# A change to a kernel

A Trainium2 kernel in Tile. Each change is traced through the code before it is run; then its result is given, and at the end why.

## The inputs

The reference program's inputs, by name, type and shape:

~~~text
L0_attn_x: float32 [32, 256, 128]
L0_attn_Wkqv: float32 [16, 128, 264]
L0_attn_bkqv: float32 [16, 264]
L0_attn_Wp: float32 [128, 128]
L0_attn_bp: float32 [128]
L0_ffn_gate_w: float32 [16, 128]
L0_ffn_e_bias: float32 [16]
L0_ffn_gate_proj: float32 [16, 64, 128]
L0_ffn_up_proj: float32 [16, 64, 128]
L0_ffn_down_proj: float32 [16, 128, 64]
L0_ffn_shared_gate_w: float32 [64, 128]
L0_ffn_shared_up_w: float32 [64, 128]
L0_ffn_shared_down_w: float32 [128, 64]
L1_attn_wq: float32 [128, 128]
L1_attn_wk: float32 [128, 128]
L1_attn_wv: float32 [128, 128]
L1_attn_wo: float32 [128, 128]
L1_ffn_w1: float32 [128, 512]
L1_ffn_b1: float32 [512]
L1_ffn_w2: float32 [512, 128]
L1_ffn_b2: float32 [128]
~~~

## The kernel

This version passes the check below. Parts that the changes do not touch are left out, as marked.

~~~python
import math
from contextlib import ExitStack
import concourse.bass as bass
import concourse.tile as tile
from concourse import mybir
from concourse._compat import with_exitstack
from concourse.masks import make_identity
F32 = mybir.dt.float32
BF16 = mybir.dt.bfloat16
AF = mybir.ActivationFunctionType
ALU = mybir.AluOpType
AX = mybir.AxisListType
PSUM = bass.MemoryType.PSUM
P = 128
B, N, D = 32, 256, 128
T = B * N
TG = 4
GT = TG * P
NG = T // GT
QUAD = 4
EPS = 1e-5
H = 16
DH = D // H
ROWS = 32
HG = P // ROWS
NHG = H // HG
NE, INTER = 16, 64
# ... lines 28 to 32 left out
class Net:
    def __init__(self, ctx, tc, w, out):
# ... lines 35 to 43 left out
        for g in range(NG):
            t = const.tile([P, TG, D], F32, name=f"x{g}")
            eng = nc.sync if g % 2 == 0 else nc.gpsimd
            eng.dma_start(out=t, in_=x[g * GT : (g + 1) * GT, :].rearrange("(t p) d -> p t d", p=P))
            self.xg.append(t)
# ... lines 49 to 58 left out
    def stats(self, pool, quad):
        nc = self.nc
        n = QUAD * TG
        mv = pool.tile([P, n, 2], F32, tag="mv", name=f"mv{quad}")
        for i in range(n):
            st = pool.tile([P, nc.vector.BN_STATS_DIM], F32, tag="st", bufs=4, name=f"st{quad}_{i}")
            nc.vector.bn_stats(st, self.xg[quad * QUAD + i // TG][:, i % TG, :])
            nc.vector.bn_aggr(mv[:, i, :], st)
        rstd = pool.tile([P, n], F32, tag="rstd", name=f"rstd{quad}")
        nc.scalar.activation(rstd, mv[:, :, 1], AF.Sqrt, bias=self.eps)
        nc.vector.reciprocal(rstd, rstd)
        return mv, rstd
    def normed(self, pool, psum, tag, g, mv, rstd, bufs=2):
        nc = self.nc
        xn = pool.tile([P, TG, D], F32, tag="xn", bufs=2, name=f"xn{g}")
        for t in range(TG):
            i = (g % QUAD) * TG + t
# ... lines 76 to 78 left out
        ps = psum.tile([P, GT], F32, tag=tag, name=f"xnT_ps{g}")
        for t in range(TG):
            nc.tensor.transpose(ps[:, t * P : (t + 1) * P], xn[:, t, :], self.ident)
        xT = pool.tile([P, GT], F32, tag="xT", bufs=bufs, name=f"xT{g}")
# ... lines 83 to 86 left out
        ps = psum.tile([P, TG, D], F32, tag=tag, name=f"y_ps{g}")
        for t in range(TG):
            nc.tensor.transpose(ps[:, t, :], yT[:, t * P : (t + 1) * P], self.ident)
        nc.vector.tensor_add(self.xg[g], ps, self.xg[g])
    def value_tiles(self, pool, n):
        nc = self.nc
        tiles = []
        for i in range(2):
            va = pool.tile([P, n, H, ROWS], F32, name=f"va{i}")
            nc.gpsimd.memset(va, 0.0)
            nc.gpsimd.memset(va[:, :, :, DH : DH + 1], 1.0)
            tiles.append(va)
        return tiles
    def causal_attention(self, prep):
        nc, tc = self.nc, self.tc
        scale = 1.0 / math.sqrt(D)
        with (
            tc.tile_pool(name="a0w", bufs=1) as wp,
            tc.tile_pool(name="a0", bufs=2) as pool,
            tc.tile_pool(name="a0ps", bufs=2, space=PSUM) as psum,
        ):
            w_v = wp.tile([P, D], F32, name="w_v")
            m_all = wp.tile([P, H, D], F32, name="m_all")
            m_bias = wp.tile([P, H], F32, name="m_bias")
            c_w = wp.tile([P, H], F32, name="c_w")
            c_0 = wp.tile([P, H], F32, name="c_0")
            bv, bp = self.load_row(wp, "bv"), self.load_row(wp, "bp")
            ones = wp.tile([P, P], F32, name="ones")
            nc.gpsimd.memset(ones, 1.0)
            mask = wp.tile([P, N], F32, name="mask")
            nc.gpsimd.memset(mask, 0.0)
            nc.gpsimd.affine_select(
                out=mask, in_=mask, pattern=[[-1, N]], compare_op=ALU.is_ge,
                fill=MASKED, base=P, channel_multiplier=1,
            )
            vas = self.value_tiles(wp, TG)
            w_p = self.load(wp, "wp")
            halves = []
            for i in range(2):
                half = [
                    pool.tile([P, HG, N], F32, tag=t, bufs=3, name=f"{n}{i}").rearrange("p h (l d) -> p (h l) d", l=2)
                    for t, n in (("p1", "wq"), ("pa", "wk"))
                ]
                for h in range(0, H // 2, HG):
                    for x, n, eng in zip(half, ("wq", "wk"), (nc.scalar, nc.sync)):
                        o = i * H // 2 + h
                        eng.dma_start(out=x[:, h : h + HG], in_=self.w[n][:, o : o + HG])
# ... lines 134 to 143 stand in the diff
            for h in range(H):
                wq, wk = (x[:, h % (H // 2)] for x in halves[h // (H // 2)])
                nc.tensor.matmul(vecs[:, 0, h : h + 1], wk, bq[:, h : h + 1], start=True, stop=True)
                nc.tensor.matmul(vecs[:, 1, h : h + 1], wq, bk[:, h : h + 1], start=True, stop=True)
            bb = wp.tile([P, H], F32, name="bb")
            nc.vector.tensor_mul(bb, bq, bk)
            nc.tensor.matmul(vecs[:, 2], ones, bb, start=True, stop=True)
            nc.vector.tensor_copy(m_bias, vecs[:, 0])
            nc.vector.tensor_copy(c_w, vecs[:, 1])
            nc.vector.tensor_copy(c_0, vecs[:, 2])
            stat = {}
            def statistics(g):
                q = g // QUAD
                if q not in stat:
                    stat[q] = [
                        pool.tile([P, QUAD * TG] + x, F32, tag=n, name=f"{n}{q}") for n, x in (("mv", [2]), ("rstd", []))
                    ]
                for t in range(TG):
                    st = pool.tile([P, nc.vector.BN_STATS_DIM], F32, tag="st", bufs=4, name=f"st{g}_{t}")
                    nc.vector.bn_stats(st, self.xg[g][:, t, :])
                    nc.vector.bn_aggr(stat[q][0][:, (g % QUAD) * TG + t, :], st)
            def deviations(q):
                mv, rstd = stat[q]
                nc.scalar.activation(rstd, mv[:, :, 1], AF.Sqrt, bias=self.eps)
                nc.vector.reciprocal(rstd, rstd)
            def normed(g):
                mv, rstd = stat[g // QUAD]
                xn = pool.tile([P, TG, D], F32, tag="xn", bufs=2, name=f"xn{g}")
                for t in range(TG):
                    i = (g % QUAD) * TG + t
                    nc.vector.tensor_scalar(
                        xn[:, t, :], self.xg[g][:, t, :], mv[:, i, 0:1], rstd[:, i : i + 1], ALU.subtract, ALU.mult
                    )
                nc.gpsimd.tensor_add(
                    self.xg[g], self.xg[g], bp.unsqueeze(1).to_broadcast([P, TG, D])
                )
# ... lines 180 to 193 stand in the diff
                    G["va"][:, :, :, 0:DH],
                    v_ps.rearrange("p t (h d) -> p t h d", h=H),
                    bv.rearrange("p (h d) -> p h d", h=H).unsqueeze(1).to_broadcast([P, TG, H, DH]),
# ... lines 197 to 203 stand in the diff
                nc.vector.tensor_add(cs, c_ps, c_0.unsqueeze(1).to_broadcast([P, TG, H]))
                nc.vector.tensor_scalar(cs, cs, scale, None, ALU.mult)
            def queries(G, hg, js):
                if js[0] == 0:
# ... lines 208 to 214 stand in the diff
                name = f"{G['g']}_{hg}_{i}"
                o = i * N
                xT = G["xT"]
                hs = slice(hg * HG, (hg + 1) * HG)
                lo = pool.tile([P, 2, HG], F32, tag="lo", bufs=3, name=f"lo_{name}")
                p0 = pool.tile([P, HG, P], F32, tag="p0", bufs=3, name=f"p0_{name}")
                p1 = pool.tile([P, HG, N], F32, tag="p1", bufs=3, name=f"p1_{name}")
                def masked(out, x, m, accum):
# ... lines 223 to 236 stand in the diff
                        )
                    for l in range(2):
                        masked(p1[:, j + l], s[:, l], mask, lo[:, 1, j + l : j + l + 1])
                    between[1 + j // 2]()
# ... lines 241 to 253 stand in the diff
                def first(j, copy):
                    ps = psum.tile([P, 2, N], F32, tag="pT", name=f"pa_ps_{name}_{j}")
                    for l in range(2):
                        nc.tensor.transpose(ps[:, l, 0:P], p0[:, j + l], self.ident)
                        nc.tensor.transpose(ps[:, l, P:], p1[:, j + l, 0:P], self.ident)
                    copy(pa[:, j : j + 2], ps)
                def second():
                    ps = psum.tile([P, HG, P], F32, tag="pT", name=f"pb_ps_{name}")
                    for j in range(HG):
                        nc.tensor.transpose(ps[:, j], p1[:, j, P:], self.ident)
                    nc.vector.tensor_copy(pb, ps)
                return (pa, pb), (lambda: first(0, nc.vector.tensor_copy), lambda: first(2, nc.scalar.copy), second)
            def mix(pair):
                G, hg = pair[0][:2]
                av = psum.tile([P, 2, N], F32, tag="av", bufs=1, name=f"av{G['g']}_{hg}")
                va = G["va"]
                for _, _, i, pa, pb in pair:
                    for k in range(2):
                        for j in range(HG):
                            nc.tensor.matmul(
                                av[j * ROWS : (j + 1) * ROWS, i, k * P :], va[:, 2 * i + k, hg * HG + j, :],
                                pb[:, j] if k else pa[:, j], start=k == 0, stop=k == 1,
                            )
                nc.scalar.copy(G["oT"][:, hg], av.rearrange("p i n -> p (i n)"))
            def divided(G, i):
# ... lines 279 to 285 stand in the diff
                            oT[:, hg, (2 * i + k) * P : (2 * i + k + 1) * P],
                            self.ident,
                        )
                    rs = pool.tile([P, H, 1], F32, tag="rs", name=f"rs{g}_{i}_{k}")
# ... lines 290 to 296 stand in the diff
                            sT_ps[:, (2 * i + k) * P : (2 * i + k + 1) * P],
                            G["sa", i][:, k].rearrange("p h d -> p (h d)"), self.ident,
                        )
# ... lines 300 to 306 stand in the diff
                nc.vector.tensor_add(x, pr, x)
            units = [(g, hg, i) for g in range(NG) for hg in range(NHG) for i in range(2)]
# ... lines 309 to 317 stand in the diff
            for q in range(1, NG // QUAD):
                at[q * QUAD * per - 8].append(lambda q=q: deviations(q))
            for g in range(NG - 1):
# ... lines 321 to 330 stand in the diff
                    queries(groups[later[0]], later[1], (2 * later[2], 2 * later[2] + 1))
                half, between = None, (lambda: None,) * 3
                if scored:
                    G, hg, i, p0, p1 = scored
                    turned, between = turn(f"{G['g']}_{hg}_{i}", p0, p1)
                    half = (G, hg, i, *turned)
# ... lines 337 to 343 stand in the diff
                if len(pair) == 2:
                    mix(pair)
                    pair.clear()
                if half:
                    pair.append(half)
                for f in at[n]:
# ... lines 350 to 355 stand in the diff
            deviations(0)
            normed(0)
            tokens(0)
            for js in ((0, 1), (2, 3)):
                queries(groups[0], 0, js)
            values(0)
            constants(0)
            scored = None
            with tc.manual_schedule(engines={mybir.EngineType.PE}):
                for n in range(last + 2):
                    scored = step(n, scored)
            G = groups[NG - 1]
            for i in range(2):
                divided(G, i)
            turned_back(G)
            projected(G)
    def routing_tiles(self, keep, dram):
        nc = self.nc
        ng = NE // NPG
        self.gate_w, self.e_bias = self.load(keep, "gate_w", nc.gpsimd), self.load_row(keep, "e_bias")
        self.before = {}
        for m in (NE, ng):
            self.before[m] = keep.tile([P, m, m], F32, name=f"before{m}")
            nc.gpsimd.memset(self.before[m], 1.0)
            nc.gpsimd.affine_select(
                out=self.before[m], in_=self.before[m], pattern=[[1, m], [-1, m]], compare_op=ALU.is_gt,
                fill=0.0, base=0, channel_multiplier=0,
            )
        self.xt = [dram.tile([P, GT], F32, name=f"xt{g}") for g in range(NG)]
        self.rows = [dram.tile([NE, GT], F32, name=f"rows{g}") for g in range(NG)]
# ... lines 386 to 392 stand in the diff
        groups = range(quad * QUAD, (quad + 1) * QUAD)
        def tile_of(name, shape):
            return pool.tile(shape, F32, tag=name, name=f"{name}{quad}")
        mv, rstd = tile_of("rmv", [P, n, 2]), tile_of("rrstd", [P, n])
        s, c = tile_of("score", [P, n, NE]), tile_of("choice", [P, n, NE])
        wt = tile_of("wt", [P, n, NE])
        def statistics(g):
            for t in range(TG):
                st = pool.tile([P, nc.vector.BN_STATS_DIM], F32, tag="rst", bufs=2, name=f"rst{g}_{t}")
                nc.vector.bn_stats(st, self.xg[g][:, t, :])
                nc.vector.bn_aggr(mv[:, (g % QUAD) * TG + t, :], st)
        def deviations():
            nc.scalar.activation(rstd, mv[:, :, 1], AF.Sqrt, bias=self.eps)
            nc.vector.reciprocal(rstd, rstd)
        parts = {}
        def normed(g):
            xn = parts["xn"] = pool.tile([P, TG, D], F32, tag="rxn", name=f"rxn{g}")
            for t in range(TG):
                i = (g % QUAD) * TG + t
                nc.gpsimd.tensor_scalar(
# ... lines 413 to 419 stand in the diff
            nc.scalar.copy(xT, ps)
# ... lines 421 to 427 stand in the diff
                )
            part = slice((g % QUAD) * TG, (g % QUAD + 1) * TG)
            nc.scalar.activation(s[:, part], logits, AF.Tanh, scale=0.5)
        def compare(part, x, m, out, name):
            k = part.stop - part.start
            a = x[:, part].unsqueeze(3).to_broadcast([P, k, m, m])
            b = x[:, part].unsqueeze(2).to_broadcast([P, k, m, m])
            gt = pool.tile([P, k, m, m], F32, tag=f"gt{m}", name=f"gt{name}")
            nc.vector.tensor_tensor(gt, b, a, ALU.is_gt)
            eq = pool.tile([P, k, m, m], F32, tag=f"eq{m}", name=f"eq{name}")
            nc.vector.tensor_tensor(eq, b, a, ALU.is_equal)
            nc.vector.tensor_mul(eq, eq, self.before[m].unsqueeze(1).to_broadcast([P, k, m, m]))
            nc.vector.tensor_add(gt, gt, eq)
            nc.vector.tensor_reduce(out[:, part], gt, AX.X, ALU.add)
        def best_groups():
            nc.vector.tensor_scalar(s, s, 0.5, 0.5, ALU.mult, ALU.add)
            nc.vector.tensor_add(c, s, self.e_bias.unsqueeze(1).to_broadcast([P, n, NE]))
            c4 = c.rearrange("p n (g e) -> p (n g) e", e=NPG)
            hi, lo = tile_of("rhi", [P, n * ng, 2]), tile_of("rlo", [P, n * ng, 2])
            nc.vector.tensor_tensor(hi, c4[:, :, 0:2], c4[:, :, 2:4], ALU.max)
            nc.vector.tensor_tensor(lo, c4[:, :, 0:2], c4[:, :, 2:4], ALU.min)
            best, nxt, lom = (tile_of(k, [P, n * ng, 1]) for k in ("best", "nxt", "lom"))
            nc.vector.tensor_tensor(best, hi[:, :, 0:1], hi[:, :, 1:2], ALU.max)
            nc.vector.tensor_tensor(nxt, hi[:, :, 0:1], hi[:, :, 1:2], ALU.min)
            nc.vector.tensor_tensor(lom, lo[:, :, 0:1], lo[:, :, 1:2], ALU.max)
            nc.vector.tensor_tensor(nxt, nxt, lom, ALU.max)
            nc.vector.tensor_add(best, best, nxt)
            rank = tile_of("rank_g", [P, n, ng])
            compare(slice(0, n), best.rearrange("p (n g) e -> p n (g e)", g=ng), ng, rank, f"g{quad}")
            kept = tile_of("kept", [P, n, ng])
            nc.vector.tensor_scalar(kept, rank, TOPK_GROUP - 0.5, None, ALU.is_lt)
            nc.vector.tensor_mul(
                c4, c4, kept.rearrange("p n g -> p (n g)").unsqueeze(2).to_broadcast([P, n * ng, NPG])
            )
        def weights(g):
            part = slice((g % QUAD) * TG, (g % QUAD + 1) * TG)
            rank = pool.tile([P, n, NE], F32, tag="rank", name=f"rank{g}")
            compare(part, c, NE, rank, f"e{g}")
            w = wt[:, part]
            nc.vector.scalar_tensor_tensor(w, rank[:, part], TOP_K - 0.5, s[:, part], ALU.is_lt, ALU.mult)
            tot = pool.tile([P, TG, 1], F32, tag="tot", name=f"tot{g}")
            nc.vector.tensor_reduce(tot, w, AX.X, ALU.add)
            nc.vector.tensor_scalar(tot, tot, 1e-20, None, ALU.add)
# ... lines 471 to 477 stand in the diff
            nc.scalar.copy(wT, ps)
            nc.sync.dma_start(out=self.rows[g], in_=wT)
        def each(f):
            return [lambda g=g: f(g) for g in groups]
        return [
            *each(statistics), deviations,
            *(lambda f=f, g=g: f(g) for g in groups for f in (normed, tokens, scored)), best_groups,
            *(lambda f=f, g=g: f(g) for g in groups for f in (weights, turned)),
        ]
    def survey_tiles(self, keep, dram):
        self.w_qkv, self.w_o = self.load(keep, "w_qkv", self.nc.sync), self.load(keep, "w_o", self.nc.sync)
        self.xc = [dram.tile([P, GT], F32, name=f"xc{g}") for g in range(NG)]
        self.rv = keep.tile([P, NG, TG], F32, name="rv")
        self.ra = keep.tile([P, NG, TG, 2, H], F32, name="ra")
        self.ends = keep.tile([P, 2, NG], F32, name="ends")
        self.flag = keep.tile([1, 1], mybir.dt.int32, name="flag")
    def survey(self, pool, psum, g):
        nc = self.nc
        mv = pool.tile([P, TG, 2], F32, tag="smv", name=f"smv{g}")
        xn = pool.tile([P, TG, D], F32, tag="sxn", bufs=1, name=f"sxn{g}")
        for t in range(TG):
            st = pool.tile([P, nc.vector.BN_STATS_DIM], F32, tag="sst", bufs=4, name=f"sst{g}_{t}")
            nc.vector.bn_stats(st, self.xg[g][:, t, :])
            nc.vector.bn_aggr(mv[:, t, :], st)
            nc.gpsimd.tensor_scalar(xn[:, t, :], self.xg[g][:, t, :], mv[:, t, 0:1], None, ALU.subtract)
        rv = self.rv[:, g]
        nc.vector.tensor_scalar(rv, mv[:, :, 1], EPS, None, ALU.add)
        nc.vector.reciprocal(rv, rv)
        ps = psum.tile([P, GT], F32, tag="w", name=f"xc_ps{g}")
        for t in range(TG):
            nc.tensor.transpose(ps[:, t * P : (t + 1) * P], xn[:, t, :], self.ident)
        xc = pool.tile([P, GT], F32, tag="sxc", name=f"sxc{g}")
        nc.scalar.copy(xc, ps)
        nc.sync.dma_start(out=self.xc[g], in_=xc)
        n2 = pool.tile([P, TG, 2 * H], F32, tag="sn2", name=f"sn2_{g}")
        for i in range(2):
            qk = psum.tile([P, 2, 2 * D], F32, tag="w", name=f"sqk{g}_{i}")
            for t in range(2):
                nc.tensor.matmul(
                    qk[:, t], xc[:, (2 * i + t) * P : (2 * i + t + 1) * P], self.w_qkv[:, 0 : 2 * D],
                    start=True, stop=True,
                )
            sq = pool.tile([P, 2, 2 * D], F32, tag="ssq", bufs=1, name=f"ssq{g}_{i}")
            nc.scalar.activation(sq, qk, AF.Square)
            nc.vector.tensor_reduce(
# ... lines 523 to 539 left out
        ps = psum.tile([1, P], F32, tag="w", name="flag_ps")
        nc.tensor.transpose(ps, least, self.ident)
        nc.vector.tensor_reduce(self.flag, ps, AX.X, ALU.min)
    def experts(self, prep):
        nc, tc = self.nc, self.tc
        NCH = NE * INTER // P
        w_g, w_u, w_d, s_g, s_u, s_d = (self.w_e[n] for n in ("w_g", "w_u", "w_d", "s_g", "s_u", "s_d"))
        with (
            tc.tile_pool(name="mo", bufs=2) as pool,
            tc.tile_pool(name="mops", bufs=2, space=PSUM) as psum,
        ):
            def fetched(g):
                xT = pool.tile([P, GT], F32, tag="xT", bufs=3, name=f"bxT{g}")
                nc.sync.dma_start(out=xT, in_=self.xt[g])
                wb = pool.tile([P, NCH, GT], F32, tag="wb", bufs=3, name=f"wb{g}")
# ... lines 555 to 562 left out
            pieces = self.preparation(NG // QUAD - 1, prep, psum, "w")
            ready = fetched(0)
            for g in range(NG):
                xT, wb = ready
                y_ps = psum.tile([P, GT], F32, tag="y", name=f"y_ps{g}")
                for c in range(NCH + 1):
# ... lines 569 to 575 left out
                    g_ps = psum.tile([P, GT], F32, tag="g", name=f"g_ps{g}_{c}")
                    nc.tensor.matmul(g_ps[:m, :], wg, xT, start=True, stop=True)
                    u_ps = psum.tile([P, GT], F32, tag="u", name=f"u_ps{g}_{c}")
                    nc.tensor.matmul(u_ps[:m, :], wu, xT, start=True, stop=True)
                    act = pool.tile([P, GT], F32, tag="act", bufs=3, name=f"act{g}_{c}")
# ... lines 581 to 585 left out
                    if c % 2 == 1 and pieces:
                        pieces.pop(0)()
                yT = pool.tile([P, GT], F32, tag="yT", name=f"yT{g}")
# ... lines 589 to 592 left out
    def queue_after(self, ins, last):
        if last is not None:
            self.tc.add_manual_dep(
                ins.ins, last.ins.name,
# ... lines 597 to 600 left out
    def hyperbolic_attention(self):
# ... lines 602 to 606 left out
        with (
            tc.tile_pool(name="a1w", bufs=1) as wp,
            tc.tile_pool(name="a1", bufs=2) as pool,
            tc.tile_pool(name="a1ps", bufs=2, space=PSUM) as psum,
        ):
# ... lines 612 to 614 left out
            for i in range(3):
                va = wp.tile([P, 2, H, ROWS], F32, name=f"va{i}")
                nc.gpsimd.memset(va, 0.0)
                nc.gpsimd.memset(va[:, :, :, DH : DH + 1], 1.0)
                vas.append(va)
            qa = wp.tile([P, 2, H, ROWS], F32, name="qa")
            nc.gpsimd.memset(qa, 0.0)
            nc.gpsimd.memset(qa[:, :, :, 9:10], 2.0)
            ka = wp.tile([P, 2, H, ROWS], F32, name="ka")
# ... lines 624 to 627 left out
            row_of = wp.tile([P, ROWS], F32, name="row_of")
# ... lines 629 to 633 left out
            def front(b, xT):
                o = (b % 2) * N
                qk = psum.tile([P, 2, 2, D], F32, tag="m", name=f"qk{b}")
                v_ps = psum.tile([P, 2, D], F32, tag="m", name=f"v1_ps{b}")
                for t in range(2):
                    xt = xT[:, o + t * P : o + (t + 1) * P]
                    nc.tensor.matmul(qk[:, t, :, :], xt, w_qkv[:, 0 : 2 * D], start=True, stop=True)
                    nc.tensor.matmul(v_ps[:, t, :], xt, w_qkv[:, 2 * D :], start=True, stop=True)
# ... lines 642 to 649 left out
                nc.scalar.copy(va[:, :, :, 0:DH], v_ps.rearrange("p t (h d) -> p t h d", h=H))
# ... lines 651 to 679 left out
            def turn(b):
                qA = pool.tile([P, NHG, N], F32, tag="qA", name=f"qA{b}")
                qB = pool.tile([P, NHG, N], F32, tag="qB", name=f"qB{b}")
                kT = pool.tile([P, NHG, N], F32, tag="kT", name=f"kT1_{b}")
                for x in (ka, qa):
                    for hg in range(0, NHG, 2):
                        ps = psum.tile([P, 2, N], F32, tag="m", name=f"T1_ps{b}_{hg}")
# ... lines 687 to 702 left out
            def pair(b, hg, j, rows_of, tt):
                qA, qB, kT = rows_of
                tiles = {
                    (part, i): psum.tile([P, 2, N], F32, tag="sc", bufs=6, name=f"sc{part}{b}_{hg}_{j + i}")
                    for part in "AB" for i in range(2)
                }
                for kc in range(2):
                    for part, q, r0 in (("A", qA, j), ("B", qB, (j + 2) % HG)):
                        for i in range(2):
                            rows = slice((r0 + i) * ROWS, (r0 + i + 1) * ROWS)
# ... lines 713 to 725 left out
            def mix(b, hg, c, va, oT):
                av = psum.tile([P, N], F32, tag="m", name=f"av1_{b}_{hg}")
                for kc in range(2):
                    for j in range(HG):
                        nc.tensor.matmul(
                            av[j * ROWS : (j + 1) * ROWS, :], va[:, kc, hg * HG + j, :], c[:, j, kc, :],
# ... lines 732 to 737 left out
            def merge(b, oT):
                g, t0 = b // 2, b % 2 * 2
                sa = pool.tile([P, 2, H, DH], F32, tag="sa", name=f"sa1_{b}")
                for k in range(2):
                    o_ps = psum.tile([P, H, ROWS], F32, tag="m", name=f"o1_ps{b}_{k}")
                    for hg in range(NHG):
                        nc.tensor.transpose(
                            o_ps[:, hg * HG : (hg + 1) * HG, :].rearrange("p h r -> p (h r)"),
# ... lines 746 to 748 left out
                    rs = pool.tile([P, H, 1], F32, tag="rs", name=f"rs1_{b}_{k}")
                    nc.vector.reciprocal(rs, o_ps[:, :, DH : DH + 1])
                    nc.vector.tensor_mul(sa[:, k], o_ps[:, :, 0:DH], rs.to_broadcast([P, H, DH]))
                sT_ps = psum.tile([P, N], F32, tag="m", name=f"sT1_ps{b}")
                for k in range(2):
                    nc.tensor.transpose(
                        sT_ps[:, k * P : (k + 1) * P], sa[:, k].rearrange("p h d -> p (h d)"), self.ident
                    )
                sT = pool.tile([P, N], F32, tag="sT", name=f"sT1_{b}")
                nc.scalar.copy(sT, sT_ps)
                pr = psum.tile([P, 2, D], F32, tag="m", name=f"pr1_{b}")
                for k in range(2):
                    nc.tensor.matmul(pr[:, k, :], sT[:, k * P : (k + 1) * P], w_o, start=True, stop=True)
                x = self.xg[g][:, t0 : t0 + 2, :]
                nc.vector.tensor_add(x, pr, x)
            acts = None
            def statistics(quad):
                nonlocal acts
                n = QUAD * TG
                mv = pool.tile([P, n, 2], F32, tag="mv", name=f"mv{quad}")
                for i in range(n):
                    st = pool.tile([P, nc.vector.BN_STATS_DIM], F32, tag="st", bufs=4, name=f"st{quad}_{i}")
                    nc.vector.bn_stats(st, self.xg[quad * QUAD + i // TG][:, i % TG, :])
                    nc.vector.bn_aggr(mv[:, i, :], st)
                rstd = pool.tile([P, n], F32, tag="rstd", name=f"rstd{quad}")
                acts = self.queue_after(nc.scalar.activation(rstd, mv[:, :, 1], AF.Sqrt, bias=self.eps), acts)
# ... lines 775 to 777 left out
            def begin(b):
                g = b // 2
                if b % 2 == 0:
                    xTs[g] = self.normed(pool, psum, "m", g, *stat)
# ... lines 782 to 785 left out
            last = None
            for b in range(B + 1):
                tts, vs = [], []
                if b + 1 < B and (b + 1) % (2 * QUAD) == 0:
                    stat = statistics((b + 1) // (2 * QUAD))
                if last:
                    ltt, lv = last
# ... lines 793 to 800 left out
                    oT = pool.tile([P, NHG, N], F32, tag="oT", bufs=1, name=f"oT1_{b - 1}")
                for hg in range(NHG):
                    if b < B:
                        tt = pool.tile([P, HG, 2, N], F32, tag="tt", bufs=5, name=f"tt{b}_{hg}")
                        for j in range(0, HG, 2):
                            pair(b, hg, j, rows_of, tt)
                        v = pool.tile([P, HG, 2, N], F32, tag="v", bufs=6, name=f"v{b}_{hg}")
                        nc.vector.scalar_tensor_tensor(v, tt, 2.0, tt, ALU.add, ALU.mult)
                        tts.append(tt)
                        vs.append(v)
                    if last:
                        c = lv[hg]
                        acts = self.queue_after(nc.scalar.activation(c, c, AF.Ln, bias=1.0), acts)
                        acts = self.queue_after(nc.scalar.activation(c, c, AF.Exp, scale=-1.0), acts)
# ... lines 815 to 819 left out
                if last:
                    merge(b - 1, oT)
                if b < B:
                    last = (tts, vs)
                    rows_of = next_rows if b + 1 < B else None
    def far_attention(self):
        nc, tc = self.nc, self.tc
        w_qkv, w_o = self.w_qkv, self.w_o
        with (
            tc.tile_pool(name="a2w", bufs=1) as wp,
            tc.tile_pool(name="a2", bufs=2) as pool,
            tc.tile_pool(name="a2ps", bufs=2, space=PSUM) as psum,
        ):
            vas = []
            for i in range(3):
                va = wp.tile([P, 2, H, ROWS], F32, name=f"fva{i}")
                nc.gpsimd.memset(va, 0.0)
                nc.gpsimd.memset(va[:, :, :, DH : DH + 1], 1.0)
                vas.append(va)
            qa = wp.tile([P, 2, H, ROWS], F32, name="fqa")
            ka = wp.tile([P, 2, H, ROWS], F32, name="fka")
# ... lines 841 to 845 left out
            def centred(g):
                xcs[g] = pool.tile([P, GT], F32, tag="xc", name=f"fxc{g}")
# ... lines 848 to 878 left out
            def values(b):
                g, ts = chunks(b)
                v_ps = psum.tile([P, 2, D], F32, tag="m", name=f"fv_ps{b}")
                for t in range(2):
                    i = ts.start + t
                    nc.tensor.matmul(
                        v_ps[:, t], xcs[g][:, i * P : (i + 1) * P], w_qkv[:, 2 * D :], start=True, stop=True
                    )
                def scaled_values():
                    for t in range(2):
                        nc.scalar.mul(
                            vas[b % 3][:, t, :, 0:DH], v_ps[:, t].rearrange("p (h d) -> p h d", h=H),
# ... lines 891 to 893 left out
            def turned(b, x, hg):
                ps = psum.tile([P, 2, N], F32, tag="m", name=f"fT_ps{b}_{hg}")
# ... lines 896 to 903 left out
            def row_tiles(b):
                return [pool.tile([P, NHG, N], F32, tag=t, name=f"f{t}{b}") for t in ("qT", "kT")]
            def scores(b, hg, rows_of):
                qT, kT = rows_of
                tiles = [psum.tile([P, 2, 2, N], F32, tag="sc", bufs=3, name=f"fs{b}_{hg}_{i}") for i in range(2)]
                for kc in range(2):
                    for j in range(HG):
                        rows = slice(j * ROWS, (j + 1) * ROWS)
                        nc.tensor.matmul(
                            tiles[j // 2][:, j % 2, kc], kT[rows, hg, kc * P : (kc + 1) * P], qT[rows, hg],
                            start=True, stop=True,
                        )
                return tiles
# ... lines 917 to 920 left out
            def mixed(b, hg, c):
                av = psum.tile([P, N], F32, tag="m", name=f"fav{b}_{hg}")
                va = vas[b % 3]
                for kc in range(2):
                    for j in range(HG):
                        nc.tensor.matmul(
                            av[j * ROWS : (j + 1) * ROWS, :], va[:, kc, hg * HG + j, :], c[:, j, kc, :],
# ... lines 928 to 930 left out
            def outputs(b, k, sa):
                o_ps = psum.tile([P, H, ROWS], F32, tag="m", name=f"fo_ps{b}_{k}")
                for hg in range(NHG):
                    nc.tensor.transpose(
                        o_ps[:, hg * HG : (hg + 1) * HG, :].rearrange("p h r -> p (h r)"),
# ... lines 936 to 938 left out
                def divided():
                    rs = pool.tile([P, H, 1], F32, tag="rs", name=f"frs{b}_{k}")
                    nc.vector.reciprocal(rs, o_ps[:, :, DH : DH + 1])
                    nc.vector.tensor_mul(sa[:, k], o_ps[:, :, 0:DH], rs.to_broadcast([P, H, DH]))
                return divided
            def turned_outputs(b, sa, sT):
                ps = psum.tile([P, N], F32, tag="m", name=f"fsT_ps{b}")
# ... lines 946 to 950 left out
            def projected(b, sT):
                g, ts = chunks(b)
                pr = psum.tile([P, 2, D], F32, tag="m", name=f"fpr{b}")
                for k in range(2):
                    nc.tensor.matmul(pr[:, k, :], sT[:, k * P : (k + 1) * P], w_o, start=True, stop=True)
                x = self.xg[g][:, ts, :]
                return lambda: nc.vector.tensor_add(x, pr, x)
            def root(who, i):
                if who:
                    nc.scalar.activation(who[1][i], who[1][i], AF.Sqrt, scale=-4.0)
            def log(who, i):
                if who:
                    nc.scalar.activation(who[1][i], who[1][i], AF.Ln, bias=1.0)
            def power(who, i):
                if who:
                    nc.scalar.activation(who[1][i], who[1][i], AF.Exp, scale=-1.0)
# ... lines 967 to 976 left out
            def run():
                scaled(0, queries_keys(0), cos[0])
                last_rows(0)
                values(0)()
# ... lines 981 to 985 left out
                tiles = scores(0, 0, next_rows)
                pv = pp = None
                for b in range(B + 2):
# ... lines 989 to 992 left out
                    if pv:
                        oTs[pv[2]] = pool.tile([P, NHG, N], F32, tag="oT", name=f"foT{pv[2]}")
                    if pp:
                        sa = pool.tile([P, 2, H, DH], F32, tag="sa", name=f"fsa{pp[2]}")
                        sT = pool.tile([P, N], F32, tag="sT", name=f"fsT{pp[2]}")
                    if b % 2 == 0 and b + 2 < B:
                        centred(b // 2 + 1)
                    def first(s):
                        if now:
                            tts.append(pool.tile([P, HG, 2, N], F32, tag="tt", bufs=6, name=f"ft{b}_{s}"))
                            vs.append(pool.tile([P, HG, 2, N], F32, tag="v", bufs=7, name=f"fv{b}_{s}"))
                            clamped(tiles[0], tts[s], vs[s], 0)
                    def second(s):
                        nonlocal tiles
                        if now:
                            old = tiles
                            if s + 1 < NHG:
                                tiles = scores(b, s + 1, rows_of)
                            elif ahead is not None:
                                tiles = scores(ahead, 0, next_rows)
# ... lines 1013 to 1038 left out
                    if ahead is not None:
                        values(ahead)()
# ... lines 1041 to 1069 left out
                    if pp:
                        projected(pp[2], sT)()
# ... lines 1072 to 1079 left out
    def feed_forward(self):
        nc, tc = self.nc, self.tc
        NCH = WIDTH // P
        with (
            tc.tile_pool(name="ffw", bufs=1) as wp,
            tc.tile_pool(name="ff", bufs=2) as pool,
            tc.tile_pool(name="ffps", bufs=2, space=PSUM) as psum,
        ):
            w1, b1, w2, b2 = (self.load(wp, n) for n in ("w1", "b1", "w2", "b2"))
            for g in range(NG):
                if g % QUAD == 0:
                    mv, rstd = self.stats(pool, g // QUAD)
                xT = self.normed(pool, psum, "m", g, mv, rstd)
                y_ps = psum.tile([P, GT], F32, tag="y", name=f"f_ps{g}")
                for c in range(NCH):
                    h_ps = psum.tile([P, GT], F32, tag="h", bufs=3, name=f"h_ps{g}_{c}")
                    nc.tensor.matmul(h_ps, w1[:, c * P : (c + 1) * P], xT, start=True, stop=True)
                    h = pool.tile([P, GT], F32, tag="h", bufs=3, name=f"h{g}_{c}")
                    nc.scalar.activation(h, h_ps, AF.Relu, bias=b1[:, c : c + 1])
                    nc.tensor.matmul(y_ps, w2[:, c, :], h, start=c == 0, stop=c == NCH - 1)
                yT = pool.tile([P, GT], F32, tag="yT", name=f"fT{g}")
# ... lines 1101 to 1103 left out
    def store(self, g):
        self.nc.sync.dma_start(
            out=self.out[g * GT : (g + 1) * GT, :].rearrange("(t p) d -> p t d", p=P), in_=self.xg[g]
        )
@with_exitstack
def tile_net(ctx: ExitStack, tc: tile.TileContext, w: dict[str, bass.AP], out: bass.AP):
    net = Net(ctx, tc, w, out)
    with (
        tc.tile_pool(name="keep", bufs=1) as keep,
        tc.tile_pool(name="keepdr", bufs=1, space=bass.MemoryType.DRAM) as dram,
    ):
        with tc.tile_pool(name="ew", bufs=1) as ew, tc.tile_pool(name="prep", bufs=1) as prep:
            net.routing_tiles(ew, dram)
            net.causal_attention(prep)
            net.expert_weights(ew)
            net.survey_tiles(keep, dram)
            net.experts(prep)
# ... lines 1121 to 1126 left out
def arrays_of(**a):
# ... lines 1128 to 1130 left out
    laid = {
# ... lines 1132 to 1141 left out
        "e_bias": a["L0_ffn_e_bias"].reshape(1, NE),
        "w_g": a["L0_ffn_gate_proj"].reshape(NE * INTER, D).T,
        "w_u": a["L0_ffn_up_proj"].reshape(NE * INTER, D).T,
# ... lines 1145 to 1156 left out
def kernel(**inputs):
# ... lines 1158 to 1169 left out
    return r.results[0]["out"].reshape(B, N, D)
~~~

## The check

Each version is built for the chip and then run in the instruction-level simulator with its race detector on. The run must end, and the outputs must be finite and agree with the reference within bounds. A version can fail by a data race, a semaphore race, a deadlock, NaN or inf, wrong values, a read of memory that it has not written, or a refusal by the build. The simulator fills memory that was never written with NaN and refuses most reads of bytes that still belong to an earlier tile. Tile gives a tile its slot at its first write; tiles of one tag take their slots in the order in which the code first writes them, while other ready work may be reordered; a deadlock over slots is found when the kernel is built.

## Change 1, to the kernel above

~~~diff
--- before.py
+++ after.py
@@ -134,10 +134,10 @@
                 halves.append(half)
             bk, bq = self.load(wp, "bk"), self.load(wp, "bq")
             nc.scalar.dma_start(out=w_v, in_=self.w["wv"])
-            vecs = psum.tile([P, 3, H], F32, tag="pj", name="vecs")
+            vecs = psum.tile([P, 3, H], F32, tag="pj", bufs=3, name="vecs")
             for h in range(0, H, HG):
                 wq, wk = (x[:, h % (H // 2) : h % (H // 2) + HG] for x in halves[h // (H // 2)])
-                ps = psum.tile([P, HG, D], F32, tag="s", bufs=3, name=f"m_ps{h}")
+                ps = psum.tile([P, HG, D], F32, tag="s", name=f"m_ps{h}")
                 for j in range(HG):
                     nc.tensor.matmul(ps[:, j], wq[:, j], wk[:, j], start=True, stop=True)
                 nc.scalar.copy(m_all[:, h : h + HG], ps)
@@ -180,14 +180,14 @@
                 oT = pool.tile([P, NHG, GT], F32, tag="oT", name=f"oT{g}")
                 groups[g] = {"g": g, "xn": xn, "va": vas[g % 2], "oT": oT}
             def tokens(g):
-                ps = psum.tile([P, GT], F32, tag="pj", name=f"xnT_ps{g}")
+                ps = psum.tile([P, GT], F32, tag="pj", bufs=3, name=f"xnT_ps{g}")
                 for t in range(TG):
                     nc.tensor.transpose(ps[:, t * P : (t + 1) * P], groups[g]["xn"][:, t, :], self.ident)
                 xT = groups[g]["xT"] = pool.tile([P, GT], F32, tag="xT", name=f"xT{g}")
                 nc.scalar.copy(xT, ps)
             def values(g):
                 G = groups[g]
-                v_ps = psum.tile([P, TG, D], F32, tag="pj", name=f"v_ps{g}")
+                v_ps = psum.tile([P, TG, D], F32, tag="pj", bufs=3, name=f"v_ps{g}")
                 for t in range(TG):
                     nc.tensor.matmul(v_ps[:, t, :], G["xT"][:, t * P : (t + 1) * P], w_v, start=True, stop=True)
                 nc.vector.tensor_add(
@@ -197,7 +197,7 @@
                 )
             def constants(g):
                 G = groups[g]
-                c_ps = psum.tile([P, TG, H], F32, tag="pj", name=f"c_ps{g}")
+                c_ps = psum.tile([P, TG, H], F32, tag="pj", bufs=3, name=f"c_ps{g}")
                 for t in range(TG):
                     nc.tensor.matmul(c_ps[:, t, :], G["xT"][:, t * P : (t + 1) * P], c_w, start=True, stop=True)
                 cs = G["cs"] = pool.tile([P, TG, H], F32, tag="cs", name=f"cs{g}")
@@ -208,7 +208,7 @@
                     tTs[G["g"], hg] = pool.tile([P, HG, GT], F32, tag="tT", bufs=3, name=f"tT{G['g']}_{hg}")
                 for j in js:
                     h = hg * HG + j
-                    ps = psum.tile([P, GT], F32, tag="pj", name=f"t_ps{G['g']}_{h}")
+                    ps = psum.tile([P, GT], F32, tag="pj", bufs=3, name=f"t_ps{G['g']}_{h}")
                     nc.tensor.matmul(ps, m_all[:, h], G["xT"], start=True, stop=True)
                     nc.scalar.activation(tTs[G["g"], hg][:, j], ps, AF.Identity, bias=m_bias[:, h : h + 1])
             def scores(G, hg, i, tT, between):
@@ -223,14 +223,14 @@
                     nc.vector.tensor_tensor_reduce(
                         out=out, in0=x, in1=m, scale=-scale, scalar=3e38, op0=ALU.add, op1=ALU.min, accum_out=accum
                     )
-                s0 = psum.tile([P, HG, P], F32, tag="s", bufs=3, name=f"s0_{name}")
+                s0 = psum.tile([P, HG, P], F32, tag="s", name=f"s0_{name}")
                 for j in range(HG):
                     nc.tensor.matmul(s0[:, j], tT[:, j, o : o + P], xT[:, o : o + P], start=True, stop=True)
                 for j in range(HG):
                     masked(p0[:, j], s0[:, j], mask[:, P:], lo[:, 0, j : j + 1])
                 between[0]()
                 for j in range(0, HG, 2):
-                    s = psum.tile([P, 2, N], F32, tag="s", bufs=3, name=f"s1_{name}_{j}")
+                    s = psum.tile([P, 2, N], F32, tag="s", name=f"s1_{name}_{j}")
                     for l in range(2):
                         nc.tensor.matmul(
                             s[:, l], tT[:, j + l, o + P : o + N], xT[:, o : o + N], start=True, stop=True
@@ -241,13 +241,14 @@
                 cs = G["cs"][:, 2 * i : 2 * i + 2, hs]
                 nc.vector.tensor_sub(lo, lo, cs)
                 nc.vector.tensor_add(lo, lo, cs)
-                for j in range(0, HG, 2):
-                    for p, c in ((p0, 0), (p1, 1)):
-                        for l in (j, j + 1):
-                            nc.scalar.activation(
-                                p[:, l], p[:, l], AF.Exp, bias=lo[:, c, l : l + 1], scale=-1.0
-                            )
-                return p0, p1
+                def exponentials():
+                    for j in range(0, HG, 2):
+                        for p, c in ((p0, 0), (p1, 1)):
+                            for l in (j, j + 1):
+                                nc.scalar.activation(
+                                    p[:, l], p[:, l], AF.Exp, bias=lo[:, c, l : l + 1], scale=-1.0
+                                )
+                return (p0, p1), exponentials
             def turn(name, p0, p1):
                 pa = pool.tile([P, HG, N], F32, tag="pa", bufs=3, name=f"pa_{name}")
                 pb = pool.tile([P, HG, P], F32, tag="pb", bufs=3, name=f"pb_{name}")
@@ -279,7 +280,7 @@
                 g, oT = G["g"], G["oT"]
                 sa = G["sa", i] = pool.tile([P, 2, H, DH], F32, tag="sa", name=f"sa{g}_{i}")
                 for k in range(2):
-                    o_ps = psum.tile([P, H, ROWS], F32, tag="pj", name=f"o_ps{g}_{i}_{k}")
+                    o_ps = psum.tile([P, H, ROWS], F32, tag="pj", bufs=3, name=f"o_ps{g}_{i}_{k}")
                     for hg in range(NHG):
                         nc.tensor.transpose(
                             o_ps[:, hg * HG : (hg + 1) * HG, :].rearrange("p h r -> p (h r)"),
@@ -290,7 +291,7 @@
                     nc.vector.reciprocal(rs, o_ps[:, :, DH : DH + 1])
                     nc.vector.tensor_mul(sa[:, k], o_ps[:, :, 0:DH], rs.to_broadcast([P, H, DH]))
             def turned_back(G):
-                sT_ps = psum.tile([P, GT], F32, tag="pj", name=f"sT_ps{G['g']}")
+                sT_ps = psum.tile([P, GT], F32, tag="pj", bufs=3, name=f"sT_ps{G['g']}")
                 for i in range(2):
                     for k in range(2):
                         nc.tensor.transpose(
@@ -300,7 +301,7 @@
                 sT = G["sT"] = pool.tile([P, GT], F32, tag="sT", bufs=1, name=f"sT{G['g']}")
                 nc.scalar.copy(sT, sT_ps)
             def projected(G):
-                pr = psum.tile([P, TG, D], F32, tag="pj", name=f"pr{G['g']}")
+                pr = psum.tile([P, TG, D], F32, tag="pj", bufs=3, name=f"pr{G['g']}")
                 for t in range(TG):
                     nc.tensor.matmul(pr[:, t, :], G["sT"][:, t * P : (t + 1) * P], w_p, start=True, stop=True)
                 x = self.xg[G["g"]]
@@ -309,9 +310,9 @@
             per = NHG * 2
             last = len(units)
             groups, tTs, pieces, pair = {}, {}, [], []
-            at = [[] for _ in range(last + 2)]
+            at = [[] for _ in range(last + 4)]
             for g in range(1, NG):
-                for f, n in ((normed, 7), (tokens, 6), (values, 4), (constants, 2)):
+                for f, n in ((normed, 7), (tokens, 6), (values, 2), (constants, 2)):
                     at[g * per - n].append(lambda f=f, g=g: f(g))
             for g in range(QUAD, NG):
                 at[g // QUAD * QUAD * per - 12 + g % QUAD].append(lambda g=g: statistics(g))
@@ -321,10 +322,10 @@
                 n = (g + 1) * per
                 at[n + 2].append(lambda g=g: divided(groups[g], 0))
                 at[n + 4].append(lambda g=g: divided(groups[g], 1))
-                at[n + 6].append(lambda g=g: turned_back(groups[g]))
-                at[n + 8].append(lambda g=g: projected(groups[g]))
+                at[n + 8].append(lambda g=g: turned_back(groups[g]))
+                at[n + 10].append(lambda g=g: projected(groups[g]))
                 if (g + 1) % QUAD == 0:
-                    at[n + 8].append(lambda g=g: pieces.extend(self.preparation(g // QUAD, prep, psum, "pj")))
+                    at[n + 10].append(lambda g=g: pieces.extend(self.preparation(g // QUAD, prep, psum, "pj", 3)))
             def step(n, scored):
                 later = units[n + 2] if n + 2 < last else None
                 if later:
@@ -337,7 +338,8 @@
                 new = None
                 if n < last:
                     g, hg, i = units[n]
-                    new = (groups[g], hg, i, *scores(groups[g], hg, i, tTs[g, hg], between))
+                    ps, exponentials = scores(groups[g], hg, i, tTs[g, hg], between)
+                    new = (groups[g], hg, i, *ps)
                 else:
                     for f in between:
                         f()
@@ -350,6 +352,8 @@
                     f()
                 if pieces:
                     pieces.pop(0)()
+                if n < last:
+                    exponentials()
                 return new
             for g in range(QUAD):
                 statistics(g)
@@ -386,7 +390,7 @@
     def expert_weights(self, keep):
         eng = self.nc.gpsimd
         self.w_e = {n: self.load(keep, n, eng) for n in ("w_g", "w_u", "w_d", "s_g", "s_u", "s_d")}
-    def preparation(self, quad, pool, psum, tag):
+    def preparation(self, quad, pool, psum, tag, bufs=2):
         nc = self.nc
         n = QUAD * TG
         ng = NE // NPG
@@ -413,7 +417,7 @@
                     xn[:, t, :], self.xg[g][:, t, :], mv[:, i, 0:1], rstd[:, i : i + 1], ALU.subtract, ALU.mult
                 )
         def tokens(g):
-            ps = psum.tile([P, GT], F32, tag=tag, name=f"rxT_ps{g}")
+            ps = psum.tile([P, GT], F32, tag=tag, bufs=bufs, name=f"rxT_ps{g}")
             for t in range(TG):
                 nc.tensor.transpose(ps[:, t * P : (t + 1) * P], parts["xn"][:, t, :], self.ident)
             xT = parts["xT"] = pool.tile([P, GT], F32, tag="rxT", name=f"rxT{g}")
@@ -421,7 +425,7 @@
             nc.sync.dma_start(out=self.xt[g], in_=xT)
         def scored(g):
             xT = parts["xT"]
-            logits = psum.tile([P, TG, NE], F32, tag=tag, name=f"logits{g}")
+            logits = psum.tile([P, TG, NE], F32, tag=tag, bufs=bufs, name=f"logits{g}")
             for t in range(TG):
                 nc.tensor.matmul(
                     logits[:, t, :], xT[:, t * P : (t + 1) * P], self.gate_w, start=True, stop=True
@@ -471,7 +475,7 @@
             nc.vector.reciprocal(tot, tot)
             nc.vector.scalar_tensor_tensor(w, w, SCALING, tot.to_broadcast([P, TG, NE]), ALU.mult, ALU.mult)
         def turned(g):
-            ps = psum.tile([NE, GT], F32, tag=tag, name=f"wT_ps{g}")
+            ps = psum.tile([NE, GT], F32, tag=tag, bufs=bufs, name=f"wT_ps{g}")
             for t in range(TG):
                 nc.tensor.transpose(ps[:, t * P : (t + 1) * P], wt[:, (g % QUAD) * TG + t, :], self.ident)
             wT = pool.tile([NE, GT], F32, tag="wT", name=f"wT{g}")
~~~

### Trace

**1. The hunks, in order.**
- Setup: `vecs` takes `bufs=3` in tag `pj`, and `m_ps` loses `bufs=3` in tag `s`, so it takes the pool default of 2.
- `tokens`, `values`, `constants`, `queries`: `pj` gets `bufs=3`.
- `scores`: `s0` and `s1` lose `bufs=3`, and the Exp loop becomes the closure `exponentials`, returned beside `(p0, p1)`.
- `divided`, `turned_back`, `projected`: `pj` gets `bufs=3`.
- Schedule table: `at` grows from `last + 2` to `last + 4` entries, and `values` moves from offset 4 to 2.
- `turned_back` moves from n+6 to n+8, `projected` and the `pieces.extend` from n+8 to n+10. `preparation` gets a fifth argument, 3.
- `step`: unpacks `ps, exponentials`, and calls `exponentials()` last when `n < last`.
- `preparation`: new parameter `bufs=2`, used by `rxT_ps`, `logits` and `wT_ps`.

**2. PSUM banks.** The pool `a0ps` has default `bufs=2`. Before: `pj` 2, `s` 3, `pT` 2, `av` 1, which is 8. After: `pj` 3, `s` 2, `pT` 2, `av` 1, again 8. The largest tiles, [P, 2, N], [P, GT] and [P, HG, D] in F32, are 2048 bytes per partition, one bank each. The Trainium skill gives 8 banks of 2 KiB per partition, so the pool fits exactly. Every printed `pj` allocation in this pool carries 3, those in `preparation` through the argument. The call in `experts`, `self.preparation(NG // QUAD - 1, prep, psum, "w")`, keeps 2.

**3. Can the `s` ring of two lock up with PE held in program order?** One step writes `s0`, `s1_0`, `s1_2`. `s1_2` takes the slot of `s0`, which the four `masked(p0[:, j], ...)` calls free; they need only `s0`, `mask`, and slots of `p0` and `lo`. `p0` of unit n reuses the slot of unit n-3, whose last reads are the transposes `turn` traced in step n-2. All of that precedes on PE, so the chain goes only backwards.

**4. The deferred Exp.** `exponentials` reads `p0`, `p1`, `lo` of its own `scores` call, because closures bind per call. It runs at the end of step n. The transposes that read the result are traced in step n+1 through `turn(..., p0, p1)`. The tuple `new = (groups[g], hg, i, *ps)` still has five items, as `G, hg, i, p0, p1 = scored` needs. At n = 128 the name is never bound, but the guard `if n < last` skips the call. In-place Exp before the transposes is preserved.

**5. `values` two steps later.** It runs in step 8g-2, before `constants` in the same list. First consumer: unit (g,0,0) is scored at 8g, turned at 8g+1, its partner is turned at 8g+2, and `mix` runs at 8g+3. `vas[g % 2]` was last read for group g-2 at about 8(g-1)+2. The new position lies between these two points.

**6. `sa` and `sT` with the later positions.** With n = 8(g+1), `divided` runs at 8g+10 and 8g+12, `turned_back` at 8g+16, `projected` at 8g+18. The next group's first `divided` is at 8(g+1)+10 = 8g+18, after `turned_back(g)`. So two slots of `sa` suffice. `sT` has one slot: read at 8g+18, rewritten at 8g+24.

**7. How far does the table run?** NG = 8192/512 = 16, `per` = 8, `last` = 128. `at` has 132 entries, 0 to 131. The largest index comes from g = NG-2 = 14: n = 120, n+10 = 130, a legal index. The driver, however, is `for n in range(last + 2): scored = step(n, scored)`, outside every hunk, and covers n = 0 to 129 only.
Entry 130 holds `projected(groups[14])`, formerly at 128 and inside the loop. After the loop the code takes `G = groups[NG - 1]` and handles group 15 alone. So `xg[14]` never receives its attention projection: `turned_back(14)` at step 128 fills `sT`, and nothing reads it. That leaves 512 tokens with wrong finite values.

**8. The same shift on `pieces`.** The list that `preparation` returns has 4 `statistics`, 1 `deviations`, 4×3 of `normed, tokens, scored`, 1 `best_groups`, and 4×2 of `weights, turned`: 26 entries. Each step pops one, after its `at[n]` functions.
- g = 3: extended at 32+10 = 42, popped in 42 to 67.
- g = 7: extended at 74, popped in 74 to 99.
- g = 11: extended at 96+10 = 106, popped in 106 to 129, which is 24 pops.

Before the change the last list was extended at 104 and popped in 104 to 129, exactly 26. Now two entries remain.

**9. Which two, and does anything drain them?** The tail of the list for quad 2 (groups 8 to 11) is `weights(11)`, `turned(11)`. The printed lines after the loop call `divided`, `turned_back` and `projected` for group 15, and no loop over `pieces` follows. In `experts` the name `pieces` is a fresh local holding quad 3.
`turned(11)` contains the only printed write of that tile, `nc.sync.dma_start(out=self.rows[g], in_=wT)`. So `rows[11]`, a DRAM tile made by `routing_tiles`, is never written.

**10. Is it read?** `experts` fetches for every g in 0 to 15. `fetched` loads `xT` from `self.xt[g]` and allocates `wb` of [P, NCH, GT]. The lines that fill `wb` are left out. `rows[g]`, of shape [NE, GT], has no other evident purpose than to supply these per-expert weights, and the printed code shows no other source for `wb`. With that, group 11 loads a DRAM tile that has no first write. `xt[11]` is unaffected, since `tokens(11)` is among the first 17 entries.

**11. Remaining places.** `vecs` receives separate `start=True, stop=True` matmuls in disjoint columns; no accumulation spans them, so the cleared bits named by the Trainium skill lose nothing. No operand moves to a new engine, and GpSimd gains no PSUM access.

**12. Weighing.** Two certain faults come from the driver that still stops at 129. The missing `projected(14)` shows only when the outputs are compared. The missing `turned(11)` leaves `rows[11]` without any writer, which should be met at its read in `experts`, earlier than any comparison. If that read were let through, the NaN fill would spread into group 11. The forecast is a read of memory that was never written, with NaN as the nearest alternative and wrong values behind it.

Verdict before the run: it reads memory that it has not written, or goes out of bounds (chance of passing: 3 in 100).

### Result

The version produced NaN or inf.

~~~text
NonfiniteError: rows11_145 has 262144 nan elements, 100%
~~~

## Trying a fix

Steps 8 to 10 found it: `rows11_145` is the tile that `turned(11)` leaves unwritten, and its NaN fill reaches `experts`. The 262144 elements, 64·8·512, likely count a broadcast read in left-out lines. Running entries 130 and 131 also restores `projected(14)` of step 7.

~~~diff
--- before.py
+++ after.py
@@ -367,5 +367,5 @@
             scored = None
             with tc.manual_schedule(engines={mybir.EngineType.PE}):
-                for n in range(last + 2):
+                for n in range(last + 4):
                     scored = step(n, scored)
             G = groups[NG - 1]
~~~

Steps 106 to 131 give 26 pops, so `turned(11)` writes `rows[11]` at 131, and 130 runs `projected(14)` before group 15's `turned_back` takes the one `sT` slot. The last `mix` runs at 129, so both added steps have no scores and no pair. They extend the manual PE order and use `pj` slots; a deadlock there or an unseen fault in a later phase remains possible but unlikely. Chance of passing: 91 in 100.

The patched version passed the check.

The run confirms that the added steps restore the unwritten rows, and its output comparison agrees with `projected(14)` being back; the patched version was not run on a chip. The patch cures the fault, adds no explicit wait and gives up no part of the change. Entry 131 is empty and serves only the last pop. The reading of 262144 as 64·8·512 is a guess at left-out lines that this run does not test.

## Why change 1 failed

The rule is arithmetic from the code: the last index of the table and the last pop of a list drained once per step must both fall inside the driver's range, unless code after the loop runs what is left. The old offsets left one step to spare for the table, whose last entry was 128, and none for the pops, which ended at 129; no line after the loop made up for a shortfall. A chip would be harmed: group 11 would take whatever its DRAM held as expert weights, and group 14 would lack its projection (not run).

The trace in hindsight. The forecast had the right cause, but its last step put a refused read first; the simulator reported NaN, which that step had named as "the nearest alternative". Steps 8 and 9 decided it.

Step 5 gives "at about 8(g-1)+2" as an estimate. The last `mix` of group g-2 falls in step 8(g-1)+1; the conclusion holds.

Step 10 rested on left-out lines for the reader of `rows[g]`; the message confirms only that the tile was met as NaN. The loss in step 7 was not reported by the failing run. The patched version runs that entry too, and its outputs agree with the reference.

To carry over. When a change delays entries in a step table or the filling of a queue drained once per step, recount the last index and the remaining drains against the driver's loop bound and whatever code runs after the loop, since a longer table does not make the loop reach its new entries.
